# A change to a kernel

A Trainium2 kernel in Tile for eight cores. Each change is traced through the code before it is run; then its result is given, and at the end why.

## The inputs

From the reference program:

~~~python
kernel_name = 'mk_sandwich_d1_jaxref_r8_e9c993'
~~~

The reference program's inputs, by name, type and shape, before any split over the cores:

~~~text
L0_attn_x: bfloat16 [16, 512, 128]
L0_attn_wq_lat: bfloat16 [128, 32]
L0_attn_wk_lat: bfloat16 [128, 32]
L0_attn_wv_lat: bfloat16 [128, 32]
L0_attn_wq_heads: bfloat16 [32, 128]
L0_attn_wk_heads: bfloat16 [32, 128]
L0_attn_wv_heads: bfloat16 [32, 128]
L0_attn_w_proj: bfloat16 [128, 128]
L0_attn_b_proj: bfloat16 [128]
L0_ffn_Ws1: bfloat16 [128, 512]
L0_ffn_bs1: bfloat16 [512]
L0_ffn_Ws2: bfloat16 [256, 128]
L0_ffn_bs2: bfloat16 [128]
L0_ffn_We1: bfloat16 [12, 128, 768]
L0_ffn_be1: bfloat16 [12, 768]
L0_ffn_We2: bfloat16 [12, 384, 128]
L0_ffn_be2: bfloat16 [12, 128]
L0_ffn_Wr: bfloat16 [128, 12]
L0_ffn_br: bfloat16 [12]
~~~

## The kernel

This version passes the check below.

~~~python
import concourse.bass as bass
import concourse.tile as tile
from concourse import mybir
BF = mybir.dt.bfloat16
F16 = mybir.dt.float16
F32 = mybir.dt.float32
U32 = mybir.dt.uint32
I16 = mybir.dt.int16
ACTF = mybir.ActivationFunctionType
ALU = mybir.AluOpType
AX = mybir.AxisListType
RD = 4
NS = 1024
WIN = [min(512, NS // (r + 1)) for r in range(12)]
CAP = [320, 216, 170, 160, 148, 128, 112, 96, 88, 80, 72, 64]
ES = 768 + 384
ET = mybir.EngineType
def input_shard_spec():
    return {"L0_attn_x": (("core_a", "core_b", "hbm"), None, None)}
def kernel(tc, ins, outs):
    nc = tc.nc
    out = outs[0]
    V, G, S, T = nc.vector, nc.gpsimd, nc.scalar, nc.tensor
    SC = 1.0 / (8.0 ** 0.5)
    EPS = 1e-5
    with tc.sbuf_pool(name="const", bufs=1) as cp, tc.sbuf_pool(name="work", bufs=2) as wp, \
            tc.sbuf_pool(name="pp", bufs=5) as ppool, \
            tc.psum_pool(name="ps_m", bufs=2) as ps_m:
        cm_s, cm_y = tc.psum_pool(name="ps_s", bufs=2), tc.psum_pool(name="ps_y", bufs=1)
        ps_s, ps_y = cm_s.__enter__(), cm_y.__enter__()
        S.preload_act_table_set("natural_log_exp_and_others")
        x = cp.tile([128, 8, 128], BF, name="x")
        lat = cp.tile([128, 96], BF, name="lat")
        hd = cp.tile([96, 128], BF, name="hd")
        xin = lambda b: ins["L0_attn_x"][b, :, :].rearrange("(h p t) c -> p h (t c)", h=2, t=2)
        xh = lambda b: x[:, 4 * b:4 * b + 4, :].rearrange("p (h t) c -> p h (t c)", h=2)
        nc.sync.dma_start(out=xh(0)[:, 0], in_=xin(0)[:, 0])
        ld = lambda e, i, n: (e.dma_start(out=lat[:, 32 * i:32 * i + 32], in_=ins[f"L0_attn_w{n}_lat"][:, :]),
                              e.dma_start(out=hd[32 * i:32 * i + 32, :], in_=ins[f"L0_attn_w{n}_heads"][:, :]))
        ld(nc.scalar, 0, "q")
        ld(nc.sync, 1, "k")
        ld(nc.scalar, 2, "v")
        nc.sync.dma_start(out=xh(0)[:, 1], in_=xin(0)[:, 1])
        nc.sync.dma_start(out=xh(1), in_=xin(1))
        wproj = cp.tile([128, 128], BF, name="wproj")
        nc.sync.dma_start(out=wproj[:], in_=ins["L0_attn_w_proj"][:, :])
        bproj = cp.tile([128, 128], BF, name="bproj")
        nc.sync.dma_start(out=bproj[:], in_=ins["L0_attn_b_proj"][:].rearrange("(o c) -> o c", o=1).broadcast_to([128, 128]))
        wraw = cp.tile([128, 524], BF, name="wraw")
        wall = cp.tile([128, 12, ES], BF, name="wall")
        wflat = wall[:].rearrange("p e h -> p (e h)")
        brow = cp.tile([128, 524], BF, name="brow")
        brs = [wp.tile([128, 8, 512], BF, name="Pw")[:].rearrange("p a b -> p (a b)")[:, 0:2304] for _ in range(2)]
        be = ins["L0_ffn_be1"][:, :].rearrange("(o e) h -> o e h", o=1)
        one = lambda a: a.rearrange("(o c) -> o c", o=1)
        nc.sync.dma_start(out=wraw[0:127, 0:512], in_=ins["L0_ffn_Ws1"][0:127, :])
        nc.sync.dma_start(out=wraw[0:127, 512:524], in_=ins["L0_ffn_Wr"][0:127, :])
        nc.sync.dma_start(out=wraw[127:128, 0:512], in_=one(ins["L0_ffn_bs1"][:]))
        nc.sync.dma_start(out=wraw[127:128, 512:524], in_=one(ins["L0_ffn_br"][:]))
        nc.sync.dma_start(out=wall[127:128, :, 0:768], in_=be)
        ws2 = cp.tile([128, 2, 128], BF, name="ws2")
        nc.sync.dma_start(out=ws2[:], in_=ins["L0_ffn_Ws2"][:, :].rearrange("(k p) d -> p k d", p=128))
        b2 = cp.tile([128, 128], BF, name="b2")
        gT = [cp.tile([128, 512], BF, name=f"gT{b}") for b in range(2)]
        for e in range(0, 12, 3):
            nc.sync.dma_start(out=wall[0:127, e:e + 3, 0:768],
                              in_=ins["L0_ffn_We1"][e:e + 3, 0:127, :].rearrange("e p h -> p e h"))
        for k in range(3):
            nc.sync.dma_start(out=wall[:, :, 768 + 128 * k:896 + 128 * k], in_=ins["L0_ffn_We2"][:, 128 * k:128 * k + 128, :].rearrange("e p d -> p e d"))
        identb = cp.tile([128, 128], BF, name="identb")
        ident = cp.tile([128, 128], F16, name="ident")
        ones = cp.tile([128, 128], BF, name="ones")
        tri = cp.tile([128, 128], BF, name="tri")
        mq = cp.tile([128, 8], F32, name="mq")
        epsc = cp.tile([128, 1], F32, name="epsc")
        nhalf = cp.tile([128, 8], F32, name="nhalf")
        onesj = cp.tile([128, 4, 32], BF, name="onesj")
        wpe = cp.tile([128, 128], BF, name="wpe")
        u32 = lambda ap: ap.bitcast(U32)
        vp, xg = [], []
        for b in range(2):
            vp.append(cp.tile([128, 4, 16, 32], BF, name=f"vp{b}"))
            xg.append(cp.tile([128, NS + 512], F16, name=f"xg{b}"))
        man = tc.manual_schedule(engines={ET.PE, ET.Activation, ET.DVE})
        man.__enter__()
        V.memset(onesj[:], 0.0)
        V.memset(wpe[:], 0.0)
        G.memset(ones[:], 1.0)
        G.affine_select(out=identb[:], in_=ones[:], pattern=[[1, 128]], compare_op=ALU.is_equal, fill=0.0, base=0, channel_multiplier=-1)
        G.memset(u32(vp[0][:].rearrange("p a b c -> p (a b c)")), 0)
        V.memset(epsc[:], EPS)
        V.memset(nhalf[:], -0.5)
        for j in range(4):
            V.memset(onesj[:, j, 8 * j:8 * j + 8], 1.0)
        V.tensor_copy(out=ident[:], in_=identb[:])
        V.tensor_reduce(out=mq[:], in_=identb[:].rearrange("p (i j d) -> p j i d", i=2, j=8), axis=AX.XY, op=ALU.add)
        def warm(n):
            for _ in range(n):
                pm = ps_m.tile([128, 4, 128], F32, name="pm", tag="m")
                T.matmul(pm[:], lhsT=wpe[:], rhs=wpe[:].unsqueeze(1).broadcast_to([128, 4, 128]), start=True, stop=True)
        iota12 = cp.tile([128, 12], F32, name="iota12")
        iota_s = cp.tile([128, NS], F16, name="iota_s")
        info0 = cp.tile([128, 4], F32, name="info0")
        eoff = cp.tile([128, 12], F32, name="eoff")
        def late_consts():
            G.memset(u32(b2[:]), 0)
            nc.sync.dma_start(out=b2[0:12, :], in_=ins["L0_ffn_be2"][:, :])
            nc.sync.dma_start(out=b2[12:13, :], in_=one(ins["L0_ffn_bs2"][:]))
            G.memset(u32(brow[96:128, :]), 0)
            for t_ in brs:
                G.memset(u32(t_[96:128]), 0)
            G.memset(u32(vp[1][:].rearrange("p a b c -> p (a b c)")), 0)
            G.affine_select(out=tri[:], in_=ones[:], pattern=[[1, 128]], compare_op=ALU.is_gt, fill=0.0, base=0, channel_multiplier=-1)
            G.iota(iota12[:], pattern=[[1, 12]], base=0, channel_multiplier=0, allow_small_or_imprecise_dtypes=True)
            G.iota(iota_s[:], pattern=[[1, NS]], base=0, channel_multiplier=0, allow_small_or_imprecise_dtypes=True)
            G.iota(info0[:], pattern=[[128, 4]], base=0, channel_multiplier=1, allow_small_or_imprecise_dtypes=True)
            G.iota(eoff[:], pattern=[[ES, 12]], base=0, channel_multiplier=0, allow_small_or_imprecise_dtypes=True)
            for b in range(2):
                G.memset(u32(gT[b][:]), 0)
                G.memset(u32(xg[b][:, NS:]), 0)
            nc.sync.dma_start(out=brow[0:127, 0:512], in_=ins["L0_ffn_Ws1"][127:128, :].broadcast_to([127, 512]))
            nc.sync.dma_start(out=brow[0:127, 512:524], in_=ins["L0_ffn_Wr"][127:128, :].broadcast_to([127, 12]))
        ws1 = cp.tile([128, 524], F16, name="ws1")
        wall16 = wflat.bitcast(F16).rearrange("p (e h) -> p e h", e=12)
        def fold_weights():
            V.tensor_tensor(out=ws1[:], in0=wraw[:], in1=brow[:], op=ALU.subtract)
            for e in range(0, 12, 3):
                r3 = lambda a: a.rearrange("p (e h) -> p e h", e=3)
                br_ = brs[(e // 3) % 2]
                nc.sync.dma_start(out=r3(br_[0:127]), in_=ins["L0_ffn_We1"][e:e + 3, 127:128, :].rearrange("e p h -> p e h").broadcast_to([127, 3, 768]))
                yield
                V.tensor_tensor(out=wall16[:, e:e + 3, 0:768], in0=wall[:, e:e + 3, 0:768], in1=r3(br_), op=ALU.subtract)
        def drain(g):
            for _ in g:
                pass
        def ln_stats(src, n, tag, act=False):
            st = wp.tile([128, n, 6], F32, name="st", tag="st" + tag)
            mv = wp.tile([128, n, 2], F32, name="mv", tag="mv" + tag)
            rs = wp.tile([128, n], F32, name="rs", tag="rs" + tag)
            for t in range(n):
                V.bn_stats(out=st[:, t, :], in_=src(t))
            for t in range(n):
                V.bn_aggr(out=mv[:, t, :], in_=st[:, t, :])
            if act:
                S.activation(out=rs[:], in_=mv[:, :, 1], func=ACTF.Ln, bias=epsc[:])
                S.activation(out=rs[:], in_=rs[:], func=ACTF.Exp, scale=-0.5)
            else:
                V.tensor_scalar(out=rs[:], in0=mv[:, :, 1], scalar1=EPS, scalar2=None, op0=ALU.add)
                G.tensor_tensor(out=rs[:], in0=rs[:], in1=nhalf[:, 0:n], op=ALU.pow)
            return mv, rs
        def normalized(src, mv, rs, xn, t0, n):
            for t in range(n):
                V.tensor_scalar(out=xn[:, t0 + t, :], in0=src(t), scalar1=mv[:, t, 0:1], scalar2=rs[:, t:t + 1], op0=ALU.subtract, op1=ALU.mult)
        mine = cp.tile([128, 8, 128], BF, name="mine")
        x1 = cp.tile([128, 8, 128], F32, name="x1")
        wqkv = cp.tile([128, 384], F16, name="wqkv")
        def qkv_weights():
            pt = ps_m.tile([96, 128], BF, name="pm", tag="m")
            T.transpose(pt[:], lat[:], identb[:])
            latT = cp.tile([96, 128], BF, name="latT")
            warm(1)
            V.tensor_copy(out=latT[:], in_=pt[:])
            pw = [ps_s.tile([128, 2, 512], F32, name="s_ps") for _ in range(2)]
            pws = [pw[0][:, 0, 0:128], pw[0][:, 1, 0:128], pw[1][:, 0, 0:128]]
            for i in range(3):
                T.matmul(pws[i], lhsT=latT[32 * i:32 * i + 32, :], rhs=hd[32 * i:32 * i + 32, :], start=True, stop=True, tile_position=(32 * i, 0))
            S.copy(out=wqkv[:, 0:256].rearrange("p (a c) -> p a c", a=2), in_=pw[0][:, :, 0:128])
            S.copy(out=wqkv[:, 256:384], in_=pws[2])
        def qkv(b, h, st):
            src = lambda t: x[:, 4 * b + 2 * h + t, :]
            first = b + h == 0
            mv, rs = ln_stats(src, 2, "a", act=(b == 0))
            yield
            xn = wp.tile([128, 2, 128], F16, name="xna")
            normalized(src, mv, rs, xn, 0, 2)
            yield
            pT = ps_m.tile([128, 2, 128], F16, name="pm", tag="m")
            for t in range(2):
                T.transpose(pT[:, t, :], xn[:, t, :], ident[:])
            xT = wp.tile([128, 256], F16, name="xTa")
            V.tensor_copy(out=xT[:].rearrange("c (p t) -> c p t", t=2), in_=pT[:].rearrange("c t p -> c p t"))
            yield
            if h == 0:
                st["qm"] = wp.tile([128, 8, 512], F16, name="qm")
                st["kT"] = wp.tile([128, 512], F16, name="kT")
            qs = slice(256 * h, 256 * h + 256)
            qm, kT = st["qm"], st["kT"]
            pq = ps_m.tile([128, 2, 256], F32, name="pm", tag="m")
            for i in range(2):
                T.matmul(pq[:, i, :], lhsT=wqkv[:, 128 * i:128 * i + 128], rhs=xT[:], start=True, stop=True)
            masks = (0, 1, 4, 5, 2, 3, 6, 7)
            if first:
                for j in masks[:2]:
                    S.activation(out=qm[:, j, qs], in_=pq[:, 0, :], func=ACTF.Copy, scale=mq[:, j:j + 1])
                masks = masks[2:]
            V.tensor_copy(out=kT[:, qs], in_=pq[:, 1, :])
            qT = wp.tile([128, 512], F16, name="qT", tag="qT")
            V.tensor_copy(out=qT[:, 0:256], in_=pq[:, 0, :])
            for j in masks:
                V.tensor_scalar(out=qm[:, j, qs], in0=qT[:, 0:256], scalar1=mq[:, j:j + 1], scalar2=None, op0=ALU.mult)
            yield
            pv = ps_m.tile([128, 2, 128], F32, name="pm", tag="m")
            for t in range(2):
                T.matmul(pv[:, t, :], lhsT=xT[:, 128 * t:128 * t + 128], rhs=wqkv[:, 256:384], start=True, stop=True)
            pv5 = pv[:].rearrange("p t (i j d) -> p t i j d", i=4, j=4)
            for j in range(4):
                V.tensor_copy(out=vp[b][:, 2 * h:2 * h + 2, j::4, 8 * j:8 * j + 8], in_=pv5[:, :, :, j, :])
        GROUPS = [[(j, 0, 256 * (j % 2), 0, 256) for j in jj] for jj in ((0, 1), (2, 3))]
        GROUPS += [[(j, 1, 128 * j, 128, 128) for j in range(4)]]
        GROUPS += [[(j, kb, 256 * kb, 256, 256) for kb in (0, 1)] for j in range(4)]
        GROUPS += [[(j, 2, 256 * (j % 2), 256, 256) for j in jj] for jj in ((0, 1), (2, 3))]
        GROUPS += [[(j, 3, 128 * j, 384, 128) for j in range(4)]]
        NG, NA = len(GROUPS), 3
        def s_mm(b, st, u):
            segs, sp = GROUPS[u // 2], u % 2
            s_ps = ps_s.tile([128, 2, 512], F32, name="s_ps")
            for (j, kb, co, q0, n) in segs:
                for s in range(2):
                    hs = slice(64 * s, 64 * s + 64)
                    T.matmul(s_ps[:, s, co:co + n], lhsT=st["kT"][hs, 128 * kb:128 * kb + 128],
                             rhs=st["qm"][hs, 4 * sp + j, q0:q0 + n], start=True, stop=True, tile_position=(64 * s, 0))
            st["s", u] = s_ps
        def softexp(b, st, u):
            segs = GROUPS[u // 2]
            P = ppool.tile([128, 2, 512], BF, name="P")
            S.activation(out=P[:], in_=st.pop(("s", u))[:], func=ACTF.Exp, scale=SC)
            kb = segs[0][1]
            v_ = None
            if kb in (1, 3) and len(segs) == 4:
                v_ = P[:].rearrange("p s (a q) -> p s a q", a=4)
                pat = [[0, 2], [0, 4], [1, 128]]
            elif segs[-1][1] == kb:
                v_ = P[:].rearrange("p s (a q) -> p s a q", a=2)[:, :, :, 0:128]
                pat = [[0, 2], [0, 2], [1, 128]]
            if v_ is not None:
                G.affine_select(out=v_, in_=v_, pattern=pat, compare_op=ALU.is_ge, fill=0.0, base=0, channel_multiplier=-1)
            st["p", u] = P
        def pv_mm(b, st, gi, den):
            h = int(gi >= NA)
            if gi in (0, NA) and not den:
                st["YD", h] = ps_y.tile([128, 2, 256], F32, name="YD", tag=f"YD{h}")
            dst = st["YD", h]
            first = bool(gi in (0, NA) and not den)
            last = bool(gi in (NA - 1, NG - 1) and den)
            Ps = [st["p", 2 * gi], st["p", 2 * gi + 1]]
            for si, (j, kb, co, q0, n) in enumerate(GROUPS[gi]):
                for i in range(4):
                    lh = onesj[:, j, :] if den else vp[b][:, kb, 4 * i + j, :]
                    T.matmul(dst[32 * i:32 * i + 32, den, q0 - 256 * h:q0 - 256 * h + n], lhsT=lh, rhs=Ps[i % 2][:, i // 2, co:co + n],
                             start=(first and si == 0), stop=(last and si == len(GROUPS[gi]) - 1), tile_position=(0, 32 * i), skip_group_check=True)
        def normalize(b, st, h):
            yd = st["YD", h]
            rec = wp.tile([128, 256], F32, name="rec")
            S.activation(out=rec[:], in_=yd[:, 1, :], func=ACTF.Ln)
            S.activation(out=rec[:], in_=rec[:], func=ACTF.Exp, scale=-1.0)
            yT = wp.tile([128, 256], BF, name="yT")
            V.tensor_tensor(out=yT[:], in0=yd[:, 0, :], in1=rec[:], op=ALU.mult)
            st["yT", h] = yT
        def post(b, st, h):
            yT = st["yT", h]
            pa = ps_m.tile([128, 2, 128], F32, name="pm", tag="m")
            T.matmul(pa[:], lhsT=identb[:], rhs=bproj[:].unsqueeze(1).broadcast_to([128, 2, 128]), start=True, stop=False, skip_group_check=True)
            for t in range(2):
                T.matmul(pa[:, t, :], lhsT=yT[:].rearrange("p (q t) -> p t q", t=2)[:, t, :], rhs=wproj[:], start=False, stop=(t == 1), skip_group_check=True)
            if h == 0:
                st["xn2"] = wp.tile([128, 4, 128], F16, name="xn2")
                st["xT2"] = wp.tile([128, 512], F16, name="xT2")
                st["mx"] = wp.tile([128, 4, 8], F32, name="mx")
                st["ix"] = wp.tile([128, 4, 8], U32, name="ix")
                st["sel2"] = wp.tile([128, 2, 4, 12], F32, name="sel2")
                st["sel"] = wp.tile([128, 4, 12], BF, name="sel")
            hs = slice(2 * h, 2 * h + 2)
            mv, rs = ln_stats(lambda t: pa[:, t, :], 2, "b")
            yield
            x1b = x1[:, 4 * b + 2 * h:4 * b + 2 * h + 2, :]
            for t in range(2):
                V.tensor_scalar(out=x1b[:, t, :], in0=pa[:, t, :], scalar1=mv[:, t, 0:1], scalar2=rs[:, t:t + 1], op0=ALU.subtract, op1=ALU.mult)
            V.tensor_tensor(out=x1b, in0=x1b, in1=x[:, 4 * b + 2 * h:4 * b + 2 * h + 2, :], op=ALU.add)
            mv, rs = ln_stats(lambda t: x1b[:, t, :], 2, "c")
            yield
            xn2, xT2 = st["xn2"], st["xT2"]
            normalized(lambda t: x1b[:, t, :], mv, rs, xn2, 2 * h, 2)
            V.memset(xn2[:, hs, 127:128], 1.0)
            yield
            pT = ps_m.tile([128, 2, 128], F16, name="pm", tag="m")
            for t in range(2):
                T.transpose(pT[:, t, :], xn2[:, 2 * h + t, :], ident[:])
            V.tensor_copy(out=xT2[:, 256 * h:256 * h + 256], in_=pT[:].rearrange("p t q -> p (t q)"))
            yield
            pl = ps_m.tile([128, 2, 12], F32, name="pm", tag="m")
            for t in range(2):
                c0 = 256 * h + 128 * t
                T.matmul(pl[:, t, :], lhsT=xT2[:, c0:c0 + 128], rhs=ws1[:, 512:524], start=True, stop=True)
            lg = wp.tile([128, 2, 12], F32, name="lg")
            V.tensor_copy(out=lg[:], in_=pl[:])
            mx, ix, sel2, sel = st["mx"], st["ix"], st["sel2"], st["sel"]
            for t in range(2):
                V.max(out=mx[:, 2 * h + t, :], in_=lg[:, t, :])
            for t in range(2):
                V.max_index(out=ix[:, 2 * h + t, :], in_max=mx[:, 2 * h + t, :], in_values=lg[:, t, :])
            ixf = wp.tile([128, 2, 2], F32, name="ixf")
            V.tensor_copy(out=ixf[:], in_=ix[:, hs, 0:2].rearrange("p t k -> p k t"))
            V.tensor_tensor(out=sel2[:, :, hs, :], in0=iota12[:].unsqueeze(1).unsqueeze(1).broadcast_to([128, 2, 2, 12]),
                            in1=ixf[:].unsqueeze(3).broadcast_to([128, 2, 2, 12]), op=ALU.is_equal)
            V.tensor_tensor(out=sel[:, hs, :], in0=sel2[:, 0, hs, :], in1=sel2[:, 1, hs, :], op=ALU.add)
        def route(b, st):
            mx, sel2, sel = st["mx"], st["sel2"], st["sel"]
            pc = ps_m.tile([128, 5, 12], F32, name="pm", tag="m")
            for t in range(4):
                T.matmul(pc[:, t + 1:5, :], lhsT=ones[:], rhs=sel[:, t, :].unsqueeze(1).broadcast_to([128, 4 - t, 12]), start=(t == 0), stop=False, skip_group_check=True)
            T.matmul(pc[:, 0:4, :], lhsT=tri[:], rhs=sel[:], start=False, stop=True, skip_group_check=True)
            cnt = wp.tile([128, 5, 12], F32, name="cnt")
            V.tensor_copy(out=cnt[:], in_=pc[:])
            key = wp.tile([128, 12], F32, name="key")
            V.scalar_tensor_tensor(out=key[:], in0=cnt[:, 4, :], scalar=16.0, in1=iota12[:], op0=ALU.mult, op1=ALU.subtract)
            q12 = [128, 12, 12]
            cm = wp.tile([128, 2, 12, 12], F32, name="cm")
            V.tensor_tensor(out=cm[:, 0], in0=key[:].unsqueeze(1).broadcast_to(q12), in1=key[:].unsqueeze(2).broadcast_to(q12), op=ALU.is_gt)
            V.tensor_tensor(out=cm[:, 1], in0=cm[:, 0], in1=cnt[:, 4, :].unsqueeze(1).broadcast_to(q12), op=ALU.mult)
            ro = wp.tile([128, 2, 12], F32, name="ro")
            V.tensor_reduce(out=ro[:], in_=cm[:], axis=AX.X, op=ALU.add)
            posE = wp.tile([128, 4, 12], F32, name="posE")
            V.tensor_tensor(out=posE[:], in0=cnt[:, 0:4, :], in1=ro[:, 1, :].unsqueeze(1).broadcast_to([128, 4, 12]), op=ALU.add)
            pp_ = wp.tile([128, 2, 4, 12], F32, name="pp_")
            V.tensor_tensor(out=pp_[:], in0=sel2[:], in1=posE[:].unsqueeze(1).broadcast_to([128, 2, 4, 12]), op=ALU.mult)
            pos = wp.tile([128, 2, 4], F32, name="pos")
            V.tensor_reduce(out=pos[:], in_=pp_[:], axis=AX.X, op=ALU.add)
            st["pos"] = pos
            yield
            vals = wp.tile([128, 2, 12], F32, name="vals")
            V.tensor_copy(out=vals[:, 0], in_=eoff[:])
            V.tensor_copy(out=vals[:, 1], in_=ro[:, 1])
            R = wp.tile([128, 12, 12], F32, name="R")
            V.tensor_tensor(out=R[:], in0=iota12[:].unsqueeze(2).broadcast_to(q12), in1=ro[:, 0, :].unsqueeze(1).broadcast_to(q12), op=ALU.is_equal)
            Rv = wp.tile([128, 2, 12, 12], F32, name="Rv", bufs=1)
            for k in range(2):
                V.tensor_tensor(out=Rv[:, k], in0=R[:], in1=vals[:, k, :].unsqueeze(1).broadcast_to(q12), op=ALU.mult)
            regs = wp.tile([128, 2, 12], F32, name="regs")
            V.tensor_reduce(out=regs[:], in_=Rv[:], axis=AX.X, op=ALU.add)
            ri = wp.tile([128, 2, 16], I16, name="ri")
            V.tensor_copy(out=ri[:, :, 0:12], in_=regs[:])
            st["ri"] = ri
            yield
            dlt = wp.tile([128, 4], F32, name="dlt")
            V.tensor_tensor(out=dlt[:], in0=mx[:, :, 1], in1=mx[:, :, 0], op=ALU.subtract)
            w2 = wp.tile([128, 2, 4], F32, name="w2")
            if b == 0:
                S.activation(out=dlt[:], in_=dlt[:], func=ACTF.Exp, scale=1.0 / 1.5)
                V.tensor_scalar(out=w2[:, 0, :], in0=dlt[:], scalar1=1.0, scalar2=None, op0=ALU.add)
                V.reciprocal(out=w2[:, 0, :], in_=w2[:, 0, :])
                V.tensor_tensor(out=w2[:, 1, :], in0=dlt[:], in1=w2[:, 0, :], op=ALU.mult)
            else:
                S.activation(out=dlt[:], in_=dlt[:], func=ACTF.Tanh, scale=0.5 / 1.5)
                G.tensor_scalar(out=w2[:, 0, :], in0=dlt[:], scalar1=-0.5, scalar2=0.5, op0=ALU.mult, op1=ALU.add)
                G.tensor_scalar(out=w2[:, 1, :], in0=dlt[:], scalar1=0.5, scalar2=0.5, op0=ALU.mult, op1=ALU.add)
            gt2 = wp.tile([128, 2, 4, 12], F32, name="gt2")
            G.tensor_tensor(out=gt2[:], in0=sel2[:], in1=w2[:].unsqueeze(3).broadcast_to([128, 2, 4, 12]), op=ALU.mult)
            gate = wp.tile([128, 4, 13], BF, name="gate")
            G.memset(gate[:, :, 12:13], 1.0)
            G.tensor_tensor(out=gate[:, :, 0:12], in0=gt2[:, 0], in1=gt2[:, 1], op=ALU.add)
            info = wp.tile([128, 4, 2, 2], F16, name="info")
            for k in range(2):
                G.tensor_copy(out=info[:, :, k, 0], in_=info0[:])
                G.tensor_copy(out=info[:, :, k, 1], in_=w2[:, k, :])
            st["info"], st["gate"] = info, gate
        def onehots(b, pos):
            P = wp.tile([128, 4, 2, NS], F16, name="Poh", bufs=1)
            for t in range(4):
                for k in range(2):
                    V.tensor_scalar(out=P[:, t, k, :], in0=iota_s[:], scalar1=pos[:, k, t:t + 1], scalar2=None, op0=ALU.is_equal)
            return P
        def dispatch(b, st):
            P, xn2, info = st["P"], st["xn2"], st["info"]
            for h in range(2):
                px = ps_m.tile([128, 512], F32, name="pm", tag="m")
                for t in range(4):
                    for k in range(2):
                        T.matmul(px[:], lhsT=xn2[:, t, :], rhs=P[:, t, k, 512 * h:512 * h + 512], start=(t + k == 0), stop=(t == 3 and k == 1))
                    yield
                (V.tensor_copy if h == 0 else S.copy)(out=xg[b][:, 512 * h:512 * h + 512], in_=px[:])
            pi = ps_m.tile([128, 8, 2], F32, name="pm", tag="m")
            for blk in range(8):
                for t in range(4):
                    for k in range(2):
                        T.matmul(pi[:, blk, :], lhsT=P[:, t, k, 128 * blk:128 * blk + 128], rhs=info[:, t, k, :], start=(t + k == 0), stop=(t == 3 and k == 1))
            sinfo = wp.tile([128, 8, 2], F32, name="sinfo")
            V.tensor_copy(out=sinfo[:], in_=pi[:])
            st["si"] = sinfo
        def scatter(b, sinfo):
            Pw = wp.tile([128, 8, 512], BF, name="Pw")
            for blk in range(8):
                V.tensor_scalar(out=Pw[:, blk, :], in0=iota_s[:, 0:512], scalar1=sinfo[:, blk, 0:1], scalar2=sinfo[:, blk, 1:2], op0=ALU.is_equal, op1=ALU.mult)
            return Pw
        def geglu(dst, nch, W, wa, wg, rhs, via_act=False):
            per = max(1, min(nch, 512 // W))
            for c0 in range(0, nch, per):
                n = min(per, nch - c0)
                hg = ps_f.tile([128, 512], F32, name="h", tag="h", bufs=4)
                ha = ps_f.tile([128, 512], F32, name="h", tag="h", bufs=4)
                for w_, h_ in ((wg, hg), (wa, ha)):
                    for c in range(n):
                        T.matmul(h_[:, W * c:W * c + W], lhsT=w_(c0 + c), rhs=rhs, start=True, stop=True)
                gel = wp.tile([128, 512], BF, name="gel", bufs=3)
                S.activation(out=gel[:, 0:n * W], in_=hg[:, 0:n * W], func=ACTF.Gelu)
                if via_act:
                    hb = wp.tile([128, 512], BF, name="hb", tag="qT")
                    S.copy(out=hb[:, 0:n * W], in_=ha[:, 0:n * W])
                    ha = hb
                V.tensor_tensor(out=dst[:, c0:c0 + n, 0:W], in0=ha[:, 0:n * W].rearrange("p (c w) -> p c w", c=n),
                                in1=gel[:, 0:n * W].rearrange("p (c w) -> p c w", c=n), op=ALU.mult)
        def shared(b, xT2):
            acts = wp.tile([128, 2, 512], BF, name="acts")
            geglu(acts, 2, 512, lambda c: ws1[:, 128 * c:128 * c + 128], lambda c: ws1[:, 256 + 128 * c:384 + 128 * c], xT2[:], via_act=(b == 0))
            return acts
        def fetch(b, ri):
            ws = {}
            _, wd = nc.values_load_multi_w_load_instructions(ri[0:1, 0, RD:12], engines=[ET.SP], min_val=0, max_val=11 * ES, skip_runtime_bounds_check_because="argsort of 12 expert counts")
            for r in range(RD, 12):
                ws[r] = wp.tile([128, ES], BF, name=f"wsort{r}", bufs=1)
                nc.sync.dma_start(out=ws[r][:], in_=wflat[:, bass.ds(wd[r - RD], ES)])
            return ws
        def experts(b, st, wsort, acts):
            ri = st["ri"]
            yg = wp.tile([128, NS + 512], BF, name="yg")
            why = "argsort of 12 expert counts; starts are sums of counts"
            _, wo = nc.values_load_multi_w_load_instructions(ri[0:1, 0, 0:RD], engines=[ET.PE], min_val=0, max_val=11 * ES, skip_runtime_bounds_check_because=why)
            _, so = nc.values_load_multi_w_load_instructions(ri[0:1, 1, 0:12], engines=[ET.PE], min_val=0, max_val=NS, skip_runtime_bounds_check_because=why)
            _, sv = nc.values_load_multi_w_load_instructions(ri[0:1, 1, 0:12], engines=[ET.Activation], min_val=0, max_val=NS, skip_runtime_bounds_check_because=why)
            w16 = wflat.bitcast(F16)
            ups = {}
            def up(r):
                act = wp.tile([128, 3, 512], BF, name="act", bufs=3)
                if r < RD:
                    w1 = lambda c: w16[:, bass.ds(wo[r] + 128 * c, 128)]
                    w2_ = lambda c: wflat[:, bass.ds(wo[r] + 768 + 128 * c, 128)]
                else:
                    ws_ = wsort[r][:]
                    w1 = lambda c: ws_.bitcast(F16)[:, 128 * c:128 * c + 128]
                    w2_ = lambda c: ws_[:, 768 + 128 * c:896 + 128 * c]
                geglu(act, 3, CAP[r], w1, lambda c: w1(3 + c), xg[b][:, bass.ds(so[r], CAP[r])], via_act=(b == 0))
                ups[r] = act, w2_
            def down(r):
                act, w2_ = ups.pop(r)
                W = CAP[r]
                py = ps_f.tile([128, 512], F32, name="y", tag="y", bufs=2)
                for c in range(3):
                    T.matmul(py[:, 0:W], lhsT=w2_(c), rhs=act[:, c, 0:W], start=(c == 0), stop=(c == 2))
                S.copy(out=yg[:, bass.ds(sv[r], W)], in_=py[:, 0:W])
            cpool = (lambda shape, dt: ps_f.tile(shape, dt, name="y", tag="y", bufs=2)) if b == 0 else (lambda shape, dt: ps_m.tile(shape, dt, name="pm", tag="m"))
            gate = st["gate"]
            ys = wp.tile([128, 8, 128], BF, name="ys")
            Pw = scatter(b, st["si"])
            def opened():
                pg = cpool([13, 512], BF)
                for t in range(4):
                    T.transpose(pg[:, 128 * t:128 * t + 128], gate[:, t, :], identb[:])
                V.tensor_copy(out=gT[b][0:13, :], in_=pg[:])
                po = cpool([128, 4, 128], F32)
                for t in range(4):
                    ts = slice(128 * t, 128 * t + 128)
                    T.matmul(po[:, t, :], lhsT=gT[b][:, ts], rhs=b2[:], start=(t == 0), stop=False, skip_group_check=True)
                    for c in range(2):
                        T.matmul(po[:, t, :], lhsT=acts[:, c, ts], rhs=ws2[:, c, :], start=False, stop=False, skip_group_check=True)
                return po
            def slots(po, b0, b1):
                pt_ = cpool([128, 8, 128], BF)
                for blk in range(b0, b1):
                    T.transpose(pt_[:, blk, :], yg[:, 128 * blk:128 * blk + 128], identb[:])
                S.copy(out=ys[:, b0:b1, :], in_=pt_[:, b0:b1, :])
                for t in range(4):
                    for blk in range(b0, b1):
                        T.matmul(po[:, t, :], lhsT=Pw[:, blk, 128 * t:128 * t + 128], rhs=ys[:, blk, :], start=False, stop=(t == 3 and blk == 7), skip_group_check=True)
            po = opened() if b else None
            up(0)
            for r in range(12):
                if r < 11:
                    up(r + 1)
                down(r)
                if b and r == 8:
                    slots(po, 0, 6)
            if b:
                slots(po, 6, 8)
            else:
                po = opened()
                slots(po, 0, 8)
            mv, rs = ln_stats(lambda t: po[:, t, :], 4, "d")
            fin = wp.tile([128, 4, 128], F32, name="fin", bufs=1)
            if b == 0:
                nm = wp.tile([128, 4], F32, name="nm")
                G.tensor_tensor(out=nm[:], in0=mv[:, :, 0], in1=rs[:], op=ALU.mult)
                G.tensor_scalar(out=nm[:], in0=nm[:], scalar1=-1.0, scalar2=0.0, op0=ALU.mult, op1=ALU.add)
                for t in range(4):
                    S.activation(out=fin[:, t, :], in_=po[:, t, :], func=ACTF.Identity, scale=rs[:, t:t + 1], bias=nm[:, t:t + 1])
                G.tensor_tensor(out=mine[:, 0:4, :], in0=fin[:], in1=x1[:, 0:4, :], op=ALU.add)
            else:
                for t in range(4):
                    V.tensor_scalar(out=fin[:, t, :], in0=po[:, t, :], scalar1=mv[:, t, 0:1], scalar2=rs[:, t:t + 1], op0=ALU.subtract, op1=ALU.mult)
                V.tensor_tensor(out=mine[:, 4:8, :], in0=fin[:], in1=x1[:, 4:8, :], op=ALU.add)
        st0, st1 = {}, {}
        gens = {"A0": qkv(0, 0, st0), "B0": qkv(0, 1, st0), "A1": qkv(1, 0, st1), "B1": qkv(1, 1, st1),
                "pA0": post(0, st0, 0), "pB0": post(0, st0, 1), "pA1": post(1, st1, 0), "pB1": post(1, st1, 1),
                "r0": route(0, st0), "r1": route(1, st1), "f": fold_weights(), "d0": dispatch(0, st0)}
        go = lambda *names: [next(gens[n], None) for n in names]
        go("A0", "A0")
        warm(9)
        qkv_weights()
        warm(1)
        go("A0")
        go("B0")
        warm(2)
        go("A0")
        warm(2)
        s_mm(0, st0, 0)
        s_mm(0, st0, 1)
        go("A0", "B0", "B0")
        late_consts()
        def attn(b, st, s0, nxt=None):
            def ahead(u):
                if u < 2 * NG:
                    s_mm(b, st, u)
                elif nxt is not None:
                    s_mm(1 - b, nxt, u - 2 * NG)
            for u in range(2 * NG):
                softexp(b, st, u)
                for f in hooks.get(s0 + u, ()):
                    go(f) if isinstance(f, str) else f()
                ahead(u + 2)
                if u >= 2:
                    pv_mm(b, st, u // 2 - 1, u % 2)
        def last0():
            for den in range(2):
                pv_mm(0, st0, NG - 1, den)
            normalize(0, st0, 1)
            warm(1)
        def hot0():
            st0["P"] = onehots(0, st0["pos"])
        hooks = {0: ["B0"], 1: ["B0"], 3: ["A1"], 5: ["A1"], 6: ["A1"], 7: ["A1"], 8: [lambda: normalize(0, st0, 0), lambda: warm(1), "A1"], 9: ["B1"], 10: ["pA0"], 11: ["B1"],
                 12: ["pA0"], 13: ["B1"], 14: ["B1", "pA0"], 15: ["B1"], 16: ["f", "f"], 17: ["pA0"], 18: ["pA0"], 19: ["f"],
                 21: [last0], 22: ["f"], 23: ["pB0"], 25: ["pB0"], 26: ["f"], 27: ["pB0"], 28: [lambda: normalize(1, st1, 0), lambda: warm(1), "pB0"], 29: ["pB0"],
                 31: ["r0"], 33: ["pA1"], 34: [hot0], 35: ["pA1", "r0"], 36: ["r0", "d0"], 37: ["pA1", "d0"], 38: ["d0"], 39: ["d0", "pA1"]}
        attn(0, st0, 0, st1)
        attn(1, st1, 2 * NG)
        for den in range(2):
            pv_mm(1, st1, NG - 1, den)
        normalize(1, st1, 1)
        man.__exit__(None, None, None)
        cm_y.__exit__(None, None, None)
        cm_s.__exit__(None, None, None)
        ofl = out[:, :, :].rearrange("(r b) (h p t) c -> b h p r (t c)", b=2, h=2, t=2)
        with tc.psum_pool(name="ps_f", bufs=1, reuse_waits="tile") as ps_f:
            ws0 = fetch(0, st0["ri"])
            for n in ("d0", "f", "pA1", "pB1"):
                drain(gens[n])
            go("r1")
            st1["P"] = onehots(1, st1["pos"])
            drain(gens["r1"])
            drain(dispatch(1, st1))
            for b, st in ((0, st0), (1, st1)):
                acts = shared(b, st["xT2"])
                ws = ws0 if b == 0 else fetch(1, st["ri"])
                experts(b, st, ws, acts)
        every = cp.tile([128, 2, 8, 512], BF, name="every")
        with tc.collective(replica_groups=[list(range(8))], shared_outs=[every[:]], sems=2) as cc:
            for b in range(2):
                cc.remote_dma_broadcast_einops(every[:, b], mine[:, 4 * b:4 * b + 4, :].rearrange("p a c -> p (a c)"), remote_sem=cc.sems[b], repeat="R p f -> S p R f")
            for b in range(2):
                cc.wait_inc(cc.sems[b], 16, acquire=[every[:, b]])
        for b in range(2):
            for h in range(2):
                (nc.sync if h == 0 else nc.scalar).dma_start(out=ofl[b, h], in_=every[:, b, :, 256 * h:256 * h + 256])
~~~

## The check

Each version is built for the chip and then run in the instruction-level simulator with its race detector on. The run must end, and the outputs must be finite and agree with the reference within bounds. A version can fail by a data race, a semaphore race, a deadlock, NaN or inf, wrong values, a read of memory that it has not written, or a refusal by the build. The simulator fills memory that was never written with NaN and refuses most reads of bytes that still belong to an earlier tile. Tile gives a tile its slot at its first write; tiles of one tag take their slots in the order in which the code first writes them, while other ready work may be reordered; a deadlock over slots is found when the kernel is built.

## Change 1, to the kernel above

~~~diff
--- before.py
+++ after.py
@@ -31,12 +31,13 @@
         S.preload_act_table_set("natural_log_exp_and_others")
         x = cp.tile([128, 8, 128], BF, name="x")
         lat = cp.tile([128, 96], BF, name="lat")
-        hd = cp.tile([96, 128], BF, name="hd")
+        hd, hdv = cp.tile([64, 128], BF, name="hd"), cp.tile([32, 128], BF, name="hdv")
+        hds = [hd, hd, hdv]
         xin = lambda b: ins["L0_attn_x"][b, :, :].rearrange("(h p t) c -> p h (t c)", h=2, t=2)
         xh = lambda b: x[:, 4 * b:4 * b + 4, :].rearrange("p (h t) c -> p h (t c)", h=2)
         nc.sync.dma_start(out=xh(0)[:, 0], in_=xin(0)[:, 0])
         ld = lambda e, i, n: (e.dma_start(out=lat[:, 32 * i:32 * i + 32], in_=ins[f"L0_attn_w{n}_lat"][:, :]),
-                              e.dma_start(out=hd[32 * i:32 * i + 32, :], in_=ins[f"L0_attn_w{n}_heads"][:, :]))
+                              e.dma_start(out=hd[32 * i:32 * i + 32, :] if i < 2 else hdv[:], in_=ins[f"L0_attn_w{n}_heads"][:, :]))
         ld(nc.scalar, 0, "q")
         ld(nc.sync, 1, "k")
         ld(nc.scalar, 2, "v")
@@ -81,17 +82,17 @@
         for b in range(2):
             vp.append(cp.tile([128, 4, 16, 32], BF, name=f"vp{b}"))
             xg.append(cp.tile([128, NS + 512], F16, name=f"xg{b}"))
-        man = tc.manual_schedule(engines={ET.PE, ET.Activation, ET.DVE})
+        man = tc.manual_schedule(engines={ET.PE, ET.Activation, ET.DVE, ET.Pool})
         man.__enter__()
         V.memset(onesj[:], 0.0)
         V.memset(wpe[:], 0.0)
         G.memset(ones[:], 1.0)
         G.affine_select(out=identb[:], in_=ones[:], pattern=[[1, 128]], compare_op=ALU.is_equal, fill=0.0, base=0, channel_multiplier=-1)
-        G.memset(u32(vp[0][:].rearrange("p a b c -> p (a b c)")), 0)
         V.memset(epsc[:], EPS)
         V.memset(nhalf[:], -0.5)
         for j in range(4):
             V.memset(onesj[:, j, 8 * j:8 * j + 8], 1.0)
+        V.memset(vp[0][:], 0.0)
         V.tensor_copy(out=ident[:], in_=identb[:])
         V.tensor_reduce(out=mq[:], in_=identb[:].rearrange("p (i j d) -> p j i d", i=2, j=8), axis=AX.XY, op=ALU.add)
         def warm(n):
@@ -154,18 +155,18 @@
         mine = cp.tile([128, 8, 128], BF, name="mine")
         x1 = cp.tile([128, 8, 128], F32, name="x1")
         wqkv = cp.tile([128, 384], F16, name="wqkv")
-        def qkv_weights():
+        def qkv_weights(i0, i1):
+            rows = slice(32 * i0, 32 * i1)
+            n = 32 * (i1 - i0)
             pt = ps_m.tile([96, 128], BF, name="pm", tag="m")
-            T.transpose(pt[:], lat[:], identb[:])
-            latT = cp.tile([96, 128], BF, name="latT")
+            T.transpose(pt[0:n], lat[:, rows], identb[:])
+            latT = wp.tile([64, 128], BF, name="latT")
             warm(1)
-            V.tensor_copy(out=latT[:], in_=pt[:])
-            pw = [ps_s.tile([128, 2, 512], F32, name="s_ps") for _ in range(2)]
-            pws = [pw[0][:, 0, 0:128], pw[0][:, 1, 0:128], pw[1][:, 0, 0:128]]
-            for i in range(3):
-                T.matmul(pws[i], lhsT=latT[32 * i:32 * i + 32, :], rhs=hd[32 * i:32 * i + 32, :], start=True, stop=True, tile_position=(32 * i, 0))
-            S.copy(out=wqkv[:, 0:256].rearrange("p (a c) -> p a c", a=2), in_=pw[0][:, :, 0:128])
-            S.copy(out=wqkv[:, 256:384], in_=pws[2])
+            V.tensor_copy(out=latT[0:n], in_=pt[0:n])
+            pw = ps_m.tile([128, 2, 128], F32, name="pm", tag="m")
+            for i in range(i1 - i0):
+                T.matmul(pw[:, i, :], lhsT=latT[32 * i:32 * i + 32, :], rhs=hds[i0 + i][32 * i:32 * i + 32, :], start=True, stop=True, tile_position=(32 * i, 0))
+            S.copy(out=wqkv[:, 128 * i0:128 * i1], in_=pw[:, 0:i1 - i0, :].rearrange("p a c -> p (a c)"))
         def qkv(b, h, st):
             src = lambda t: x[:, 4 * b + 2 * h + t, :]
             first = b + h == 0
@@ -344,15 +345,9 @@
             dlt = wp.tile([128, 4], F32, name="dlt")
             V.tensor_tensor(out=dlt[:], in0=mx[:, :, 1], in1=mx[:, :, 0], op=ALU.subtract)
             w2 = wp.tile([128, 2, 4], F32, name="w2")
-            if b == 0:
-                S.activation(out=dlt[:], in_=dlt[:], func=ACTF.Exp, scale=1.0 / 1.5)
-                V.tensor_scalar(out=w2[:, 0, :], in0=dlt[:], scalar1=1.0, scalar2=None, op0=ALU.add)
-                V.reciprocal(out=w2[:, 0, :], in_=w2[:, 0, :])
-                V.tensor_tensor(out=w2[:, 1, :], in0=dlt[:], in1=w2[:, 0, :], op=ALU.mult)
-            else:
-                S.activation(out=dlt[:], in_=dlt[:], func=ACTF.Tanh, scale=0.5 / 1.5)
-                G.tensor_scalar(out=w2[:, 0, :], in0=dlt[:], scalar1=-0.5, scalar2=0.5, op0=ALU.mult, op1=ALU.add)
-                G.tensor_scalar(out=w2[:, 1, :], in0=dlt[:], scalar1=0.5, scalar2=0.5, op0=ALU.mult, op1=ALU.add)
+            S.activation(out=dlt[:], in_=dlt[:], func=ACTF.Tanh, scale=0.5 / 1.5)
+            G.tensor_scalar(out=w2[:, 0, :], in0=dlt[:], scalar1=-0.5, scalar2=0.5, op0=ALU.mult, op1=ALU.add)
+            G.tensor_scalar(out=w2[:, 1, :], in0=dlt[:], scalar1=0.5, scalar2=0.5, op0=ALU.mult, op1=ALU.add)
             gt2 = wp.tile([128, 2, 4, 12], F32, name="gt2")
             G.tensor_tensor(out=gt2[:], in0=sel2[:], in1=w2[:].unsqueeze(3).broadcast_to([128, 2, 4, 12]), op=ALU.mult)
             gate = wp.tile([128, 4, 13], BF, name="gate")
@@ -370,7 +365,7 @@
                     V.tensor_scalar(out=P[:, t, k, :], in0=iota_s[:], scalar1=pos[:, k, t:t + 1], scalar2=None, op0=ALU.is_equal)
             return P
         def dispatch(b, st):
-            P, xn2, info = st["P"], st["xn2"], st["info"]
+            P, xn2 = st["P"], st["xn2"]
             for h in range(2):
                 px = ps_m.tile([128, 512], F32, name="pm", tag="m")
                 for t in range(4):
@@ -378,6 +373,7 @@
                         T.matmul(px[:], lhsT=xn2[:, t, :], rhs=P[:, t, k, 512 * h:512 * h + 512], start=(t + k == 0), stop=(t == 3 and k == 1))
                     yield
                 (V.tensor_copy if h == 0 else S.copy)(out=xg[b][:, 512 * h:512 * h + 512], in_=px[:])
+            info = st["info"]
             pi = ps_m.tile([128, 8, 2], F32, name="pm", tag="m")
             for blk in range(8):
                 for t in range(4):
@@ -502,16 +498,16 @@
                 "r0": route(0, st0), "r1": route(1, st1), "f": fold_weights(), "d0": dispatch(0, st0)}
         go = lambda *names: [next(gens[n], None) for n in names]
         go("A0", "A0")
-        warm(9)
-        qkv_weights()
-        warm(1)
-        go("A0")
-        go("B0")
+        warm(5)
+        qkv_weights(0, 2)
         warm(2)
         go("A0")
-        warm(2)
+        warm(1)
+        go("B0")
+        go("A0")
         s_mm(0, st0, 0)
         s_mm(0, st0, 1)
+        qkv_weights(2, 3)
         go("A0", "B0", "B0")
         late_consts()
         def attn(b, st, s0, nxt=None):
@@ -521,9 +517,12 @@
                 elif nxt is not None:
                     s_mm(1 - b, nxt, u - 2 * NG)
             for u in range(2 * NG):
+                hs = hooks.get(s0 + u, ())
+                go(*[f for f in hs if isinstance(f, str)])
                 softexp(b, st, u)
-                for f in hooks.get(s0 + u, ()):
-                    go(f) if isinstance(f, str) else f()
+                for f in hs:
+                    if not isinstance(f, str):
+                        f()
                 ahead(u + 2)
                 if u >= 2:
                     pv_mm(b, st, u // 2 - 1, u % 2)
@@ -534,10 +533,10 @@
             warm(1)
         def hot0():
             st0["P"] = onehots(0, st0["pos"])
-        hooks = {0: ["B0"], 1: ["B0"], 3: ["A1"], 5: ["A1"], 6: ["A1"], 7: ["A1"], 8: [lambda: normalize(0, st0, 0), lambda: warm(1), "A1"], 9: ["B1"], 10: ["pA0"], 11: ["B1"],
-                 12: ["pA0"], 13: ["B1"], 14: ["B1", "pA0"], 15: ["B1"], 16: ["f", "f"], 17: ["pA0"], 18: ["pA0"], 19: ["f"],
-                 21: [last0], 22: ["f"], 23: ["pB0"], 25: ["pB0"], 26: ["f"], 27: ["pB0"], 28: [lambda: normalize(1, st1, 0), lambda: warm(1), "pB0"], 29: ["pB0"],
-                 31: ["r0"], 33: ["pA1"], 34: [hot0], 35: ["pA1", "r0"], 36: ["r0", "d0"], 37: ["pA1", "d0"], 38: ["d0"], 39: ["d0", "pA1"]}
+        hooks = {2: ["B0"], 4: ["B0"], 3: ["A1"], 5: ["A1"], 7: ["A1"], 8: [lambda: normalize(0, st0, 0), lambda: warm(1), "A1"], 9: ["A1"], 10: ["B1", "f", "f"], 11: ["pA0"], 12: ["B1"],
+                 13: ["pA0", "f"], 14: ["B1"], 15: ["pA0", "B1"], 16: ["B1"], 17: ["pA0"], 18: ["f"], 19: ["pA0"], 20: ["f"],
+                 21: [last0], 23: ["pB0"], 25: ["pB0"], 27: ["pB0"], 28: [lambda: normalize(1, st1, 0), lambda: warm(1)], 29: ["pB0"], 30: ["pA1"], 31: ["pB0"],
+                 32: ["pA1"], 33: ["r0"], 34: ["pA1"], 36: [hot0], 38: ["d0"], 39: ["d0"]}
         attn(0, st0, 0, st1)
         attn(1, st1, 2 * NG)
         for den in range(2):
@@ -548,8 +547,7 @@
         cm_s.__exit__(None, None, None)
         ofl = out[:, :, :].rearrange("(r b) (h p t) c -> b h p r (t c)", b=2, h=2, t=2)
         with tc.psum_pool(name="ps_f", bufs=1, reuse_waits="tile") as ps_f:
-            ws0 = fetch(0, st0["ri"])
-            for n in ("d0", "f", "pA1", "pB1"):
+            for n in ("r0", "d0", "f", "pA1", "pB1"):
                 drain(gens[n])
             go("r1")
             st1["P"] = onehots(1, st1["pos"])
@@ -557,7 +555,7 @@
             drain(dispatch(1, st1))
             for b, st in ((0, st0), (1, st1)):
                 acts = shared(b, st["xT2"])
-                ws = ws0 if b == 0 else fetch(1, st["ri"])
+                ws = fetch(b, st["ri"])
                 experts(b, st, ws, acts)
         every = cp.tile([128, 2, 8, 512], BF, name="every")
         with tc.collective(replica_groups=[list(range(8))], shared_outs=[every[:]], sems=2) as cc:
~~~

### Trace

1. The diff, hunk by hunk.
 - `hd` becomes [64,128] for q and k; a new `hdv` [32,128] holds v, and `hds` lists them.
 - `ET.Pool` joins the manual schedule. Zeroing `vp[0]` moves from Pool to a Vector memset.
 - `qkv_weights(i0, i1)` runs in two calls. Its `pw` moves from two `s_ps` tiles in `ps_s` to one `pm` tile [128,2,128] F32 in `ps_m`; `latT` moves to `wp` as [64,128].
 - `route` uses Tanh for both batches, and `dispatch` reads `st["info"]` later.
 - The prologue is reordered; string hooks run before `softexp` and callables after it.
 - The `hooks` table is new. `r0` is finished in the drain, and `fetch(0)` moves into the expert loop.

2. `hd` and `hdv`. `ld` writes `hd[0:32]` for i=0, `hd[32:64]` for i=1 and `hdv[:]` for i=2. The readers take `hds[i0 + i][32 * i:32 * i + 32, :]`. Call (0,2) reads `hd` rows 0-31 and 32-63; call (2,3) has i=0 and reads `hdv` rows 0-31. Every byte is written under the name that is read. The stationary side matches: call (2,3) transposes `lat[:, 64:96]` into `pt[0:32]`, copies it to `latT[0:32]` and reads those rows. No unwritten row is touched.

3. `vp[0]`. `V.memset(vp[0][:], 0.0)` precedes the Vector copies of A0's fifth segment, and the tile is in SBUF, so the operand is legal. The copies overwrite the diagonal stripes and the zeros remain elsewhere. Tile tracks both writes; this place closes.

4. The new first call, `qkv_weights(0, 2)`. The tile is `pw = ps_m.tile([128, 2, 128], F32, name="pm", tag="m")`: 2*128*4 = 1024 bytes per partition, less than one 2 KiB bank, and PSUM slots are padded to a bank. So `pw[:, 0, :]` is bytes 0-511 and `pw[:, 1, :]` is bytes 512-1023 of the same bank, over all four quadrants.
 The writes are `T.matmul(pw[:, i, :], ..., tile_position=(32 * i, 0))`. For i=0 the row tile is (0,0), for i=1 it is (32,0), and each contracts over 32 partitions. Nothing but the second's weight load sits between them on the TensorE queue.
 Question: can both be in flight and write the bank together? The Trainium skill's TensorE page says that matmuls in distinct row groups run concurrently, starting about 4 ns apart. With 128 columns each, they overlap nearly throughout.

5. Does anything order those two writes? Queue order on TensorE is in-order start and completion, which does not separate them in time. The columns are disjoint, so there is no data dependency between them. The Trainium skill's PSUM page states that different row tiles may not access one PSUM bank at the same time, that software must synchronise them, and that two such writes to one bank and quadrant raise `PSUM_COLLISION`, disjoint addresses in a bank colliding all the same. Tile gives two TensorE instructions queue order only, which it names as insufficient across row tiles.

6. How did the former code stand here? `ps_s` tiles are [128,2,512] F32, 4 KiB, two banks. `pw[0][:, 0]` and `pw[0][:, 1]` lay in different banks and `pw[1][:, 0]` in a third, so three row tiles had three banks. `s_mm` likewise puts `s_ps[:, 0]` and `s_ps[:, 1]`, for row tiles 0 and 64, in separate banks. In `pv_mm` the tiles are column tiles, (0, 32*i), on different quadrants. The compacted `pw` is therefore the only place where two row tiles share a bank. Call (2,3) has a single matmul and no partner.

7. Prologue order. A0's fourth segment reads `wqkv[:, 0:256]`, written by the first call; the fifth reads `wqkv[:, 256:384]`, written by the second, which is emitted before `go("A0", "B0", "B0")`. `s_mm(0, st0, 0)` uses group 0: keys 0-127 and queries 0-255, all from A0. `s_mm` for u=6 (group 3, queries 256-511) is emitted at u=4; B0's fourth segment ran at hook 2. Group 7 reads `vp[0][:, 2]`, written by B0's fifth segment at hook 4. Nothing is read early.

8. Hook counts. A1 has five entries (3, 5, 7, 8, 9), B1 five (10, 12, 14, 15, 16), pA0 five (11, 13, 15, 17, 19), pB0 five (23, 25, 27, 29, 31), and `f` five (10 twice, 13, 18, 20). `ws1` is made at 10 and first read at 19. `s_mm(1, ...)` begins at u=18, after A1 and B1. `route` starts at 33, after pB0's last at 31; `hot0` at 36 uses `pos`, and `d0` starts at 38 with `P` set. pA1 gets three segments and the drain the rest.

9. Deadlock over slots with Pool in order? `ppool` has 5 buffers: P for u=2g is last read at 2g+3 by `pv_mm` with den=1, and its slot is wanted at 2g+5. P_18 is read in `last0` at 21, its slot wanted at 23. YD0 of batch 1 is first written at 22, after `normalize(0, st0, 0)` at 8; YD1 at 28, after 21. For `pm`, `pl` is written and last read at 31 and pA1's `pa` (30) is last read at 32, so `pc` at 33 finds a free slot. Each wait points back in emission order, and Pool follows that same order, so no cycle appears.

10. Tail. `r0` is drained before `d0`, so `st["info"]` exists when `dispatch` now reads it, after the `px` loops. `ri` exists before `fetch(0)`. The Tanh weights, 0.5 - 0.5*tanh(d/3) and 0.5 + 0.5*tanh(d/3), equal the softmax of two at temperature 1.5, so values agree.

11. Weighing. One fault stands: two concurrent row tiles, (0,0) and (32,0), write the one bank of `pw` with no wait between them, in the prologue and on every schedule. The other places closed. The forecast is a data race in the form of a PSUM bank conflict, met before any wrong value reaches the output.

Verdict before the run: it fails with a data race (chance of passing: 6 in 100).

### Result

The version failed with a data race.

~~~text
concourse.bass_interp.WorkerRaceCondition: Worker process crashed during simulation: 1 (exit code 1), 2 (exit code 1), 3 (exit code 1), 4 (exit code 1), 5 (exit code 1), 6 (exit code 1), 7 (exit code 1), 8 (exit code 1)
Worker 1 raised bass_rust.PsumBankConflict: PSUM bank conflict (core 0): PE WRITE(pm_216) and the earlier PE WRITE(pm_216) both use PSUM bank 0, partitions 0-31, and nothing orders them: the earlier instruction is PE instruction #16 and engine PE is only synchronized with PE instructions through #14. PSUM collision: two Tensor Engine matmuls from different row tiles (stationary operands at SBUF partitions 0 and 32, tiling mode 32x128) write the same PSUM bank quadrant (partitions 0-127 and 0-127) without ordering. The PE array runs different row tiles of one tiling mode concurrently; on trn2 t [cut]
Prior Instruction I-217 :  PE Matmult wait:S[PE_88]>=7 out=[dt.float32@pm_216_set:[[256, 128], [1, 128]]] in=[dt.bfloat16@hd_115_set:[[128, 32], [1, 128]], dt.bfloat16@latT_212_set:[[128, 32], [1, 128]]] start_tensor_calc=True stop_tensor_calc=True tile_size=(32, 128) tile_position=(0, 0) ldweights=False  update:S[PE_88]++1 layer=timed_kernel
Current Instruction I-218 :  PE Matmult wait:S[DMAHW2_88]>=16 out=[dt.float32@pm_216_set+128:[[256, 128], [1, 128]]] in=[dt.bfloat16@hd_115_set+4096:[[128, 32], [1, 128]], dt.bfloat16@latT_212_set+4096:[[128, 32], [1, 128]]] start_tensor_calc=True stop_tensor_calc=True tile_size=(32, 128) tile_position=(32, 0) ldweights=False  update:S[PE_88]++1 layer=timed_kernel
Prior Instruction Traceback:
File "kernel.py", line 502, in kernel
qkv_weights(0, 2)
File "kernel.py", line 168, in qkv_weights
T.matmul(pw[:, i, :], lhsT=latT[32 * i:32 * i + 32, :], rhs=hds[i0 + i][32 * i:32 * i + 32, :], start=True, stop=True, tile_position=(32 * i, 0))
~~~

## Trying a fix

Steps 4 and 5 found it: I-217 and I-218 are the i=0 and i=1 matmuls of `qkv_weights(0, 2)`, row tiles 0 and 32, both writing `pm_216`, bank 0. A repair must supply separate banks. `ps_s` suits only call (0,2); in call (2,3) its slots hold unread scores.

~~~diff
--- before.py
+++ after.py
@@ -164,8 +164,8 @@
             warm(1)
             V.tensor_copy(out=latT[0:n], in_=pt[0:n])
-            pw = ps_m.tile([128, 2, 128], F32, name="pm", tag="m")
+            pw = ps_s.tile([128, 2, 512], F32, name="s_ps") if i0 == 0 else ps_m.tile([128, 2, 128], F32, name="pm", tag="m")
             for i in range(i1 - i0):
-                T.matmul(pw[:, i, :], lhsT=latT[32 * i:32 * i + 32, :], rhs=hds[i0 + i][32 * i:32 * i + 32, :], start=True, stop=True, tile_position=(32 * i, 0))
-            S.copy(out=wqkv[:, 128 * i0:128 * i1], in_=pw[:, 0:i1 - i0, :].rearrange("p a c -> p (a c)"))
+                T.matmul(pw[:, i, 0:128], lhsT=latT[32 * i:32 * i + 32, :], rhs=hds[i0 + i][32 * i:32 * i + 32, :], start=True, stop=True, tile_position=(32 * i, 0))
+            S.copy(out=wqkv[:, 128 * i0:128 * i1].rearrange("p (a c) -> p a c", c=128), in_=pw[:, 0:i1 - i0, 0:128])
         def qkv(b, h, st):
             src = lambda t: x[:, 4 * b + 2 * h + t, :]
~~~

With 512 F32 per row of `pw`, the two row tiles write different banks. The PSUM total stays 2 + 4 + 2 = 8 banks. The second `s_mm` now reuses the slot of `pw` and waits for its `S.copy`, which is emitted earlier, so no cycle arises. Call (2,3) keeps its single matmul in `ps_m`. What remains is a later fault in the new hooks or the Pool order that the early stop hid; none is found in the code. Chance of passing: 87 in 100.

The patched version passed the check.

The run confirms that the patch cures the fault for the check; the patched version was not run on a chip. It gives up the compact `pw` of call (0,2). The second `s_mm` reuses the slot after its `S.copy`, on which `kT` and `qm` depend in any case. No other place to mend shows. "A repair must supply separate banks" is too strong: ordering the two matmuls would also satisfy the rule. "suits only call (0,2)" holds at the printed place of call (2,3).

## Why change 1 failed

The deciding rule is in the Trainium skill's PSUM page: different row tiles may not write one bank quadrant together, and software must order them. The former kernel was protected by giving its three products three banks.

A chip would be harmed whenever the two overlap: the page measured error 1004 at 4 or more fp32 columns, and here there are 128.

The trace in hindsight. The forecast was right, by the right cause. Step 4 found the shared bank, step 5 the missing order, and step 6 the layout that protected the former kernel.

One phrase is loose: step 11's "with no wait between them" holds only in the sense that neither matmul waits for the other. I-218 does carry a wait, `S[DMAHW2_88]>=16`, but for a DMA and not for I-217, so the finding stands. For the same reason step 4's "overlap nearly throughout" is a guess, and step 11 goes too far in calling the two concurrent "on every schedule": a late DMA could part them. What holds on every schedule is that nothing orders them.

Recounted and sound: the 1024 bytes, five entries each for A1, B1, pA0, pB0 and `f`, `s_mm(1, ...)` from 18, and slots wanted at 2g+5. The patched version keeps the lines of steps 2, 3 and 7 to 10, so its pass settles those doubts for the check.

To carry over. When matmuls of one tiling mode with different row positions in `tile_position` get a smaller PSUM tile, compute the byte offset of each output and check that no two row tiles share a bank quadrant, or that a wait for the earlier matmul's completion or an explicit drain orders those that share one. If the output moves to another pool, recount that pool's slots at the call's place in the order.
